# A change to a kernel

A Trainium2 kernel in raw Bass for eight cores. Each change is traced through the code before it is run; then its result is given, and at the end why.

## The inputs

From the reference program:

~~~python
kernel_name = 'mk_adj_resnorm_d2_adj_r2_e01957'
_drawn_inputs = setup_inputs
def setup_inputs(seed: int=0):
    np.random.seed(seed)
    _w = jnp.asarray
    def _rec_inputs():
        import jax
        import jax.numpy as jnp
        _gk = jax.random.key(seed)
        x = -0.0002928 + 1 * jax.random.normal(jax.random.fold_in(_gk, 1), (2048, 512), jnp.float32)
        _a = jax.random.bernoulli(jax.random.fold_in(_gk, 2), 0.000976562, (2048, 2048))
        _a = jnp.logical_or(_a, jnp.swapaxes(_a, -1, -2))
        _a = jnp.logical_or(_a, jnp.eye(2048, dtype=bool))
        _af = _a.astype(jnp.float32)
        adj = _af
        return (x, adj)
    x, adj = _rec_inputs()
    def _L0_gnn_setup():
        import jax, jax.numpy as jnp
        import numpy as np
        N = 2048
        D_IN = 512
        H = 16
        DH = D_IN // H
        ALPHA = 0.2
        MASK_VAL = -65500.0
        key = jax.random.key(seed)
        ks = jax.random.split(key, 7)
        x = jax.random.normal(ks[0], (N, D_IN), dtype=jnp.float32)
        adj = jax.random.randint(ks[1], (N, N), 0, 2).astype(jnp.float32)
        s = 1.0 / np.sqrt(D_IN)
        W_seq = jax.random.normal(ks[2], (D_IN, D_IN), dtype=jnp.float32) * s
        a1 = jax.random.normal(ks[3], (DH,), dtype=jnp.float32) / np.sqrt(DH)
        a2 = jax.random.normal(ks[4], (DH,), dtype=jnp.float32) / np.sqrt(DH)
        W_out = jax.random.normal(ks[5], (D_IN, D_IN), dtype=jnp.float32) * s
        b_out = jax.random.normal(ks[6], (D_IN,), dtype=jnp.float32) * 0.01
        return {'x': x, 'adj': adj, 'W_seq': W_seq, 'a1': a1, 'a2': a2, 'W_out': W_out, 'b_out': b_out}
    _L0_gnn_all = _L0_gnn_setup()
    _L0_gnn_in = {k: v for k, v in _L0_gnn_all.items() if k in ('W_seq', 'a1', 'a2', 'W_out', 'b_out')}
    del _L0_gnn_all
    def _L1_gnn_setup():
        import jax, jax.numpy as jnp
        import numpy as np
        N = 4096
        IN_FEATURES = 512
        OUT_FEATURES = 512
        key = jax.random.key(seed)
        k_x, k_adj, k_w, k_b = jax.random.split(key, 4)
        x = jax.random.normal(k_x, (N, IN_FEATURES), dtype=jnp.float32)
        adj = jax.random.uniform(k_adj, (N, N), dtype=jnp.float32)
        stdv = 1.0 / np.sqrt(OUT_FEATURES)
        weight = jax.random.uniform(k_w, (IN_FEATURES, OUT_FEATURES), dtype=jnp.float32, minval=-stdv, maxval=stdv)
        bias = jax.random.uniform(k_b, (OUT_FEATURES,), dtype=jnp.float32, minval=-stdv, maxval=stdv)
        return {'x': x, 'adj': adj, 'weight': weight, 'bias': bias}
    _L1_gnn_all = _L1_gnn_setup()
    _L1_gnn_in = {k: v for k, v in _L1_gnn_all.items() if k in ('weight', 'bias')}
    del _L1_gnn_all
    return {'x': x, 'adj': adj, 'L0_gnn_W_seq': _L0_gnn_in['W_seq'], 'L0_gnn_a1': _L0_gnn_in['a1'], 'L0_gnn_a2': _L0_gnn_in['a2'], 'L0_gnn_W_out': _L0_gnn_in['W_out'], 'L0_gnn_b_out': _L0_gnn_in['b_out'], 'L1_gnn_weight': _L1_gnn_in['weight'], 'L1_gnn_bias': _L1_gnn_in['bias']}
def setup_inputs(seed=0):
    import zlib
    import numpy as np
    out = dict(_drawn_inputs(seed))
    spreads = {}
    factors = {'L0_gnn_b_out': 3.896, 'L1_gnn_bias': 3.878}
    for name, (base, spread) in spreads.items():
        noise = np.random.default_rng([zlib.crc32(name.encode()), seed]).standard_normal(out[name].shape)
        drawn = base * np.exp(spread * noise) if base else spread * noise
        out[name] = jnp.asarray(drawn.astype(out[name].dtype))
    for name, factor in factors.items():
        out[name] = (out[name] * factor).astype(out[name].dtype)
    return out
~~~

## The kernel

This version passes the check below. Parts that the changes do not touch are left out, as marked.

~~~python
import numpy as np
import concourse.bass as bass
from concourse import mybir
from contextlib import ExitStack
P = 128
N = 2048
D = 512
H = 16
DH = D // H
T = N // P
KC = D // P
CORES = 8
# ... lines 13 to 15 left out
OTHER = T - OT
# ... lines 17 to 23 left out
BUFFERS = 4
ROW = N + K
ORDER = [0, LONG] + list(range(1, RT))
# ... lines 27 to 29 left out
HELPED = (SETS - 2, SETS - 1)
HELP = 3
AHEAD = 6
TABLE = D + 2 * H
BLOCK = 4
# ... lines 35 to 40 stand in the diff
NB = N // CB
C = DH + 1
# ... lines 43 to 45 left out
NCH = T // CH
# ... lines 47 to 51 left out
UP = 64.0
# ... lines 53 to 56 left out
WX = D + 2 * H
# ... lines 58 to 65 left out
class Room:
    def __init__(self, nc, ctx, stage, io):
        self.nc, self.ctx, self.stage, self.sems, self.again = nc, ctx, stage, io["sems"], io["again"]
    def sb(self, name, shape, dt):
        return self.ctx.enter_context(self.nc.sbuf_tensor(name, shape, dt))
    def pb(self, name, shape, dt):
        return self.ctx.enter_context(self.nc.psum_tensor(name, shape, dt))
    def sem(self, name):
        if (self.stage, name) not in self.sems:
            taken = self.again.pop() if self.again else self.nc.alloc_semaphore(f"{self.stage}_{name}")
            self.sems[self.stage, name] = taken
        return self.sems[self.stage, name]
class Kept:
    def __init__(self, nc, ctx, io):
        r = Room(nc, ctx, "kept", io)
        self.sc = r.sb("scores", [P, T, 2, H], fp32)
# ... lines 82 to 85 left out
        self.w16 = [[r.sb(f"w_{m}{w}", [P, KC, D], fp16) for w in ("h", "l")] for m in ("out", "gcn")]
# ... lines 87 to 89 left out
class Lists:
    def __init__(self, nc, ctx, io):
# ... lines 92 to 109 left out
        self.aux_listed_in = r.sem("aux_listed_in")
        self.long_edges_in = r.sem("long_edges_in")
# ... lines 112 to 118 stand in the diff
        self.rows_ended = [edges[:, u] for u in range(ROWS)]
        self.row_ends = edges[:, :, N:ROW]
        self.rest = edges[:, ROWS, 0:N]
        self.rest_ended = edges[:, ROWS]
        self.node = room[:, features + (ROWS + 1) * ROW:features + (ROWS + 1) * ROW + N]
def prepare(nc, kept, lists, io):
    with ExitStack() as ctx:
        r = Room(nc, ctx, "prepare", io)
        sb, pb, sem = r.sb, r.pb, r.sem
        sc = kept.sc
        xs, rows, idx = lists.xs, lists.rows, lists.idx
        xp = [sb(f"x{w}", [P, KC, 2, CB], fp16) for w in ("h", "l")]
        wf = sb("wf", [P, KC, D], fp32)
# ... lines 132 to 136 left out
        wp16 = [sb(f"w{w}", [P, KC, WX], fp16) for w in ("h", "l")]
        av = sb("av", [P, 2, DH], fp32)
        wa = sb("wa", [P, KC, 2 * H], fp32)
# ... lines 140 to 148 stand in the diff
        past = sb("past", [P, OTHER, RT - OT - 1], fp32)
        in_tile = sb("in_tile", [P, OTHER], fp32)
# ... lines 151 to 154 left out
        before = sb("before", [P, P], fp16)
# ... lines 156 to 174 left out
        long_sofar = sb("long_sofar", [P, RT + 1], fp16)
        long_far = sb("long_far", [P, RT], fp32)
# ... lines 177 to 183 stand in the diff
        counts = small[:, 0:OTHER + 1]
        listed_at = small[:, 16:16 + 2 * (RT - OT)].rearrange("p (q c) -> p q c", c=2)
        seen = small[:, 32:32 + OTHER]
# ... lines 187 to 190 left out
        x_loaded = [sem(f"x_loaded{b}") for b in range(NB)]
# ... lines 192 to 200 left out
        multiplied = sem("multiplied")
        wa_step = sem("wa_step")
# ... lines 203 to 215 stand in the diff
        rank_step = sem("rank_step")
        picked = sem("picked")
# ... lines 218 to 223 left out
        long_step = sem("long_step")
        long_counted = sem("long_counted")
# ... lines 226 to 237 stand in the diff
                return io[name].rearrange("(k p) n -> p k n", p=P)
            sp.dma_start(wf[:], split_rows("w_seq")).then_inc(w_loaded, 16)
# ... lines 240 to 248 left out
            sp.dma_start(w2f[0], split_rows("w_out")).then_inc(w2_loaded[0], 16)
            sp.wait_ge(w_split, KC // 2)
            sp.wait_ge(multiplied, 2 * KC)
            sp.dma_start(w2f[1], split_rows("w_gcn")).then_inc(w2_loaded[1], 16)
            sp.wait_ge(wa_step, KC)
            sp.dma_start(lists.aux[:, 0:OT, :], io["aux"][0:OWN, :].rearrange("(t p) n -> p t n", p=P)
# ... lines 255 to 266 stand in the diff
            nc.gpsimd.memset(warm[:, 0:1], 0.0).then_inc(warmed, 1)
# ... lines 268 to 298 left out
            for k in range(KC):
                for a in range(2):
                    nc.gpsimd.tensor_tensor(prod[k][:, a].rearrange("p (h d) -> p h d", h=H),
                                            wf[:, k].rearrange("p (h d) -> p h d", h=H),
# ... lines 303 to 311 left out
            for t in range(OT, RT):
# ... lines 313 to 319 stand in the diff
                                             ).then_inc(lists.aux_listed_in, 16)
        @block.scalar
        def _(act):
            def x_cut(b):
                act.wait_ge(x_loaded[b], 16)
# ... lines 325 to 345 stand in the diff
                    act.wait_ge(own_edges_in[t], 16)
                else:
                    act.wait_ge(edges_in[t % ROWS], 16 * ((t - OT) // ROWS + 1))
                    act.wait_ge(wa_step, KC)
                if t:
                    act.wait_ge(degreed, t)
                nc.scalar.activation(own16[:, t] if t < OT else junk, rows[t % ROWS], ACT.Copy,
                                     accum_out=degree[:, t:t + 1]).then_inc(degreed, 1)
            def w2_cut(m):
                act.wait_ge(w2_loaded[m], 16)
                nc.scalar.activation(kept.w16[m][0][:], w2f[m], ACT.Copy, scale=UP).then_inc(w2_high[m], 1)
# ... lines 357 to 359 left out
            for k in range(0, KC, 2):
                nc.scalar.activation(wp16[0][:, k:k + 2, 0:D], wf[:, k:k + 2], ACT.Copy, scale=UP).then_inc(w_high, 1)
# ... lines 362 to 407 stand in the diff
                                        ALU.add).then_inc(wa_step, 1)
# ... lines 409 to 414 left out
            for k in range(0, KC, 2):
                dve.wait_ge(w_high, k // 2 + 1)
                nc.vector.scalar_tensor_tensor(wp16[1][:, k:k + 2, 0:D], wf[:, k:k + 2], UP, wp16[0][:, k:k + 2, 0:D],
                                               ALU.mult, ALU.subtract).then_inc(w_split, 1)
            x_low(0)
# ... lines 420 to 425 stand in the diff
            dve.wait_ge(filled, 14)
            nc.vector.tensor_copy(flag16[:, 0:OTHER], flag[:]).then_inc(flag_step, 1)
# ... lines 428 to 433 stand in the diff
            nc.vector.tensor_scalar(lists.verdict[:, 0:1], counts[:, OTHER:OTHER + 1], float(LISTED), None, ALU.is_gt)
# ... lines 435 to 447 left out
                                    spread(ids[:][:, :, None, :], [P, OTHER, RT - OT, 2]), ALU.mult).then_inc(picked, 1)
# ... lines 449 to 456 stand in the diff
                                           ALU.is_equal, ALU.mult).then_inc(idx_step, 1)
# ... lines 458 to 463 left out
            nc.vector.tensor_copy(long_data[:, OT:RT, 0], listed_at[:, :, 0]).then_inc(idx_step, 1)
# ... lines 465 to 479 stand in the diff
            search(4)
# ... lines 481 to 518 left out
            nc.vector.tensor_scalar(lists.idx_s1[:, LONG:LONG + 1], long_pad[:], float(TABLE // H), None, ALU.mult)
            nc.vector.tensor_copy(lists.s1[:, 0:OT], sc[:, 0:OT, 0, :])
        @block.tensor
        def _(pe):
# ... lines 523 to 534 stand in the diff
                if t >= 2:
                    pe.wait_ge(tile_scored, t - 1)
                for k in range(KC):
                    for m, (x, w) in enumerate(PARTS):
                        last = nc.tensor.matmul(psc[t % 2][:], x_tile(x, k, t), wp16[w][:, k, D:WX],
                                                start=(k == 0 and m == 0), stop=(k == KC - 1 and m == 2))
                last.then_inc(scored, 1)
            def count_long():
                pe.wait_ge(long_step, 5)
                nc.tensor.matmul(long_counts, before[:], long16[:], start=True, stop=False)
                nc.tensor.matmul(long_counts, lists.ones16[:], long_sofar[:], start=False, stop=True).then_inc(long_counted, 1)
            def list_long():
                pe.wait_ge(long_picked, RT)
                for t in range(RT):
                    last = nc.tensor.matmul(long_at, long_picks[:, t, :], long_data[:, t, :], start=(t == 0),
                                            stop=(t == RT - 1))
                last.then_inc(long_listed, 1)
                for t in range(RT):
                    last = nc.tensor.transpose(plong[:, t, :], long_picks[:, t, :], kept.idb[:])
# ... lines 554 to 559 stand in the diff
                for t in range(OT):
# ... lines 561 to 590 stand in the diff
        r = Room(nc, ctx, "lists", io)
        sb, pb, sem = r.sb, r.pb, r.sem
        nodes, s1, idx = lists.nodes, lists.s1, lists.idx
        wh, wl = kept.w16[0]
# ... lines 595 to 627 left out
        pacc = [pb(f"pacc{u}", [P, D], fp32) for u in range(4)]
        ph = pb("ph", [P, 2, KC, P], fp16)
        pm = pb("pm", [P, D], fp32)
        pg = [pb(f"pg{u}", [P, 2, OWN], fp32) for u in range(2)]
# ... lines 632 to 683 left out
        x_split = sem("x_split")
# ... lines 685 to 706 left out
        def _(pool):
            def fetch(n):
                for k in range(edges_of(n)):
                    nc.gpsimd.indirect_dma_start(
                        nodes[:, n % BUFFERS, k, :], None, io["table"],
                        bass.IndirectOffsetOnAxis(ap=lists.edges[:, ORDER[n], k:k + 1], axis=0)
                    ).then_inc(nodes_in[n % BUFFERS], 16)
            def fetch_scores(n):
                if ORDER[n] >= OT:
                    nc.gpsimd.indirect_dma_start(
                        s1[:, ORDER[n], :], None, io["table"].rearrange("n (r h) -> (n r) h", h=H),
# ... lines 718 to 730 left out
            def weigh_last(n):
                pool.wait_ge(e_ready, n + 1)
                first, at = by_dve(n), (2 * HELP - 1) * HELPED.index(n)
                for k in range(first, K):
                    v = nodes[:, n % BUFFERS, k, 2 * H:TABLE].rearrange("p (h d) -> p h d", h=H)
                    nc.gpsimd.tensor_tensor(v, v, spread(el[:, n % 2, k, :][:, :, None], [P, H, DH]),
                                            ALU.mult).then_inc(last_weighed, 1)
                for j, k in enumerate(range(first + 1, K)):
                    pool.wait_ge(last_weighed, at + HELP + j)
                    total = nodes[:, n % BUFFERS, first, 2 * H:TABLE]
                    nc.gpsimd.tensor_tensor(total, total, nodes[:, n % BUFFERS, k, 2 * H:TABLE],
                                            ALU.add).then_inc(last_weighed, 1)
            for c, value in enumerate((EPS, -0.5, -1.0)):
# ... lines 744 to 761 left out
        def _(act):
# ... lines 763 to 765 left out
            def x1_high(t):
# ... lines 767 to 770 left out
                nc.scalar.activation(xp[:, u, 0], z[:, u], ACT.Identity, bias=shift[:, u], scale=rs[:, u]).then_inc(x1_ready, 1)
                if t < RT - 1:
                    nc.scalar.activation(x1(t), z[:, u], ACT.Identity, bias=shift[:, u], scale=rs[:, u]).then_inc(x1_ready, 1)
            def high(t):
# ... lines 775 to 778 left out
                nc.scalar.activation(hp[:, u, 0], ht[:, u], ACT.Copy).then_inc(h_high, 1)
            def elu_exp(t):
# ... lines 781 to 784 left out
                nc.scalar.activation(ye[:, u], y[:, u], ACT.Relu, scale=-1.0).then_inc(y_neg, 1)
                act.wait_ge(y_neg, t + 1)
                nc.scalar.activation(ye[:, u], ye[:, u], ACT.Exp, scale=-1.0).then_inc(y_exp, 1)
            def turned(t):
# ... lines 789 to 791 left out
                nc.scalar.activation(h_t[:, t % 2].rearrange("p w k n -> p (w k n)"),
                                     ph[:].rearrange("p w k n -> p (w k n)"), ACT.Copy).then_inc(h_out, 1)
            act.wait_ge(lists.aux_own_in, 16)
            act.wait_ge(lists.aux_listed_in, 16 * (RT - OT))
            nc.scalar.activation(lists.from_own[:], lists.al, ACT.Copy).then_inc(al_high, 1)
            edge_exp(0)
            for n in SLOTS:
                if n - 1 == ORDER.index(LONG):
                    act.wait_ge(den_ready, n)
                    nc.scalar.activation(den16[:, 0], den[:, LONG], ACT.Copy).then_inc(part_high, 1)
                    act.wait_ge(set_summed, n)
                    nc.scalar.activation(part[:, 0], bank(n - 1)[:], ACT.Copy).then_inc(part_high, 1)
# ... lines 804 to 820 left out
            for u in range(2):
# ... lines 822 to 825 left out
                nc.scalar.activation(kept.g16[0][:, 2 * u:2 * u + 2], pg[u][:], ACT.Copy).then_inc(sums_high, 1)
        @block.vector
        def _(dve):
# ... lines 829 to 846 left out
            def edge_low(n):
# ... lines 848 to 850 left out
                nc.vector.tensor_tensor(es[:, u, 0:c], ed[:, u, 0:c], spread(guard[:, s:s + 1, :], [P, c, H]),
                                        ALU.subtract).then_inc(e_low, 1)
# ... lines 853 to 861 left out
            def weigh(n, k):
                if k == 0:
                    dve.wait_ge(e_ready, n + 1)
                at = nodes[:, n % BUFFERS, k, 2 * H:TABLE].rearrange("p (h d) -> p h d", h=H)
                nc.vector.tensor_tensor(at, at, spread(el[:, n % 2, k, :][:, :, None], [P, H, DH]),
# ... lines 867 to 883 left out
            def h_low(t):
                dve.wait_ge(h_high, t + 1)
                nc.vector.tensor_tensor(hp[:, t % 2, 1], ht[:, t % 2], hp[:, t % 2, 0], ALU.subtract).then_inc(h_split, 1)
            def biased(t):
                dve.wait_ge(mixed, t + 1)
                nc.vector.scalar_tensor_tensor(y[:, t % 2], pm[:], 1.0 / UP, kept.bias[:, 0, :], ALU.mult,
# ... lines 890 to 911 left out
            def x_last(t):
                if t == RT - 1:
                    dve.wait_ge(rstd_ready, t + 1)
                    nc.vector.tensor_scalar(x1(t), z[:, t % 2], mv[:, t % 2, 0:1], rs[:, t % 2], ALU.subtract,
                                            ALU.mult).then_inc(x1_ready, 1)
            def x_low(t):
                dve.wait_ge(x1_ready, 2 * t + 2)
                nc.vector.tensor_tensor(xp[:, t % 2, 1], x1(t), xp[:, t % 2, 0], ALU.subtract).then_inc(x_split, 1)
# ... lines 920 to 934 left out
            def bound_scores():
                nc.vector.tensor_reduce(smax[:], kept.sc[:].rearrange("p t s h -> p (s h) t"), AX.X,
# ... lines 937 to 948 left out
            def part_low(n):
                dve.wait_ge(part_high, 1)
                nc.vector.tensor_tensor(den16[:, 1], den[:, LONG], den16[:, 0], ALU.subtract).then_inc(part_split, 1)
                dve.wait_ge(part_high, 2)
                nc.vector.tensor_tensor(part[:, 1], bank(n)[:], part[:, 0], ALU.subtract).then_inc(part_split, 1)
# ... lines 954 to 967 left out
            for n in SLOTS:
# ... lines 969 to 974 left out
                if n >= SETS:
# ... lines 976 to 985 left out
                    do(x_low, norm)
# ... lines 987 to 1011 left out
                do(x_low, norm)
# ... lines 1013 to 1017 left out
            for u in range(2):
                dve.wait_ge(sums_high, u + 1)
                nc.vector.tensor_tensor(kept.g16[1][:, 2 * u:2 * u + 2], pg[u][:], kept.g16[0][:, 2 * u:2 * u + 2],
                                        ALU.subtract)
        @block.tensor
        def _(pe):
            def sum_edges(n, ks):
                last = None
                for k in ks:
# ... lines 1027 to 1035 left out
                    last = nc.tensor.matmul(bank(n)[:], kept.idf[:], nodes[:, n % BUFFERS, k, 2 * H:TABLE], start=(k == 0),
                                            stop=(ORDER[n] == LONG and k == LONG_K - 1))
                return last
            def add_long(t):
                for w in range(2):
                    last = nc.tensor.matmul(bank(ORDER.index(t))[:], lists.long_row[:, t, :], part[:, w], start=False,
                                            stop=(w == 1))
                last.then_inc(summed, 1)
            def h_turn(t):
# ... lines 1045 to 1047 left out
                for w in range(2):
                    for k in range(KC):
                        last = nc.tensor.transpose(ph[:, w, k, :], hp[:, t % 2, w, k * P:(k + 1) * P], kept.idb[:])
                last.then_inc(h_turned, 1)
            def mix(t):
# ... lines 1053 to 1055 left out
                for k in range(KC):
                    for m, (x, w) in enumerate(PARTS):
                        last = nc.tensor.matmul(pm[:], h_t[:, t % 2, x, k, :], (wh, wl)[w][:, k, :],
                                                start=(k == 0 and m == 0), stop=(k == KC - 1 and m == 2))
                last.then_inc(mixed, 1)
            def gather(t):
                pe.wait_ge(x_split, t + 1)
                pe.wait_ge(al_high, 1)
                for k in range(KC):
                    for w in range(2):
                        last = nc.tensor.matmul(pg[k // 2][:, k % 2], xp[:, t % 2, w, k * P:(k + 1) * P],
                                                lists.from_own[:, t, :], start=(t == 0 and w == 0 and k % 2 == 0),
                                                stop=(t == RT - 1 and w == 1), skip_group_check=True)
                    if t == RT - 1 and k == 1:
                        last.then_inc(first_sums, 1)
                last.then_inc(gathered, 1)
# ... lines 1072 to 1080 left out
            for n in SLOTS:
                now = mixed_in(n)
                ks = [] if n >= SETS else range(edges_of(n) if n not in HELPED else by_dve(n) + 1)
                if n - 1 == ORDER.index(LONG):
# ... lines 1085 to 1087 left out
                    for t in range(RT):
                        for w in range(2):
                            last = nc.tensor.matmul(pden[:, t, :], lists.long_row[:, t, :], den16[:, w], start=(w == 0),
                                                    stop=(w == 1))
                    last.then_inc(den_summed, 1)
# ... lines 1093 to 1121 left out
class Dense:
    def __init__(self, nc, ctx, io):
        r = Room(nc, ctx, "dense", io)
        self.V = r.sb("V", [P, T, H, CW], fp16)
        self.adjT = r.sb("adjT", [P, RT, T, P], u8)
        self.S2 = r.sb("S2", [P, H, 2, T], fp32)
# ... lines 1128 to 1137 left out
def dense_values(nc, kept, ways, io):
    with ExitStack() as ctx:
        r = Room(nc, ctx, "dense_values", io)
        sb, pb, sem = r.sb, r.pb, r.sem
        V, S2, sc = ways.V, ways.S2, kept.sc
        xs = V[:].rearrange("p t h c -> p (t h c)")[:, 0:2 * KC * N].bitcast(fp32).rearrange("p (k n) -> p k n", k=KC)
        xp = [sb(f"dx{w}", [P, KC, N], fp16) for w in ("h", "l")]
        wf = sb("dwf", [P, KC, D], fp32)
        wp16 = [sb(f"dw{w}", [P, KC, D], fp16) for w in ("h", "l")]
        vt = sb("vt", [P, 2, H, 2, C], fp32)
        tt = sb("tt", [P, T, H], fp32)
        F = sb("F", [P, 2, T, H], fp32)
        s1r = sb("s1r", [H, N], fp32)
        psq = [pb(f"dpsq{u}", [P, D], fp32) for u in range(2)]
        pst = [pb(f"pst{b}", [H, CB], fp32) for b in range(NB)]
# ... lines 1153 to 1159 left out
        x_high = sem("x_high")
        x_split = sem("x_split")
# ... lines 1162 to 1169 left out
        def _(sp):
            sp.dma_start(wf[:], io["w_seq"].rearrange("(k p) n -> p k n", p=P)).then_inc(w_loaded, 16)
            for k in range(KC):
                sp.dma_start(xs[:, k, :], io["x_t"][k * P:(k + 1) * P, :]).then_inc(x_loaded[k], 16)
            sp.wait_ge(scores_out, NB)
# ... lines 1175 to 1177 left out
        def _(act):
            act.wait_ge(exp_in, 1)
            nc.scalar.activation(F[:, 0], tt[:], ACT.Exp).then_inc(exp_out, 1)
            nc.scalar.activation(F[:, 1], tt[:], ACT.Exp, scale=SLOPE).then_inc(exp_out, 1)
            act.wait_ge(w_loaded, 16)
            nc.scalar.activation(wp16[0][:], wf[:], ACT.Copy, scale=UP).then_inc(w_high, 1)
            for k in range(KC):
                act.wait_ge(x_loaded[k], 16)
                nc.scalar.activation(xp[0][:, k], xs[:, k], ACT.Copy).then_inc(x_high, 1)
            for t in range(T):
                act.wait_ge(scaled, 2 * t + 2)
                nc.scalar.activation(V[:, t, :, 0:CV], vt[:, t % 2].rearrange("p h a c -> p h (a c)"),
                                     ACT.Copy).then_inc(v_high, 1)
        @block.vector
        def _(dve):
            for b in range(NB):
                dve.wait_ge(scores_turned, b + 1)
                nc.vector.tensor_copy(s1r[:, b * CB:(b + 1) * CB], pst[b][:]).then_inc(scores_out, 1)
            nc.vector.tensor_tensor(tt[:], sc[:, :, 1, :], spread(kept.G[:, None, H:2 * H], [P, T, H]),
                                    ALU.subtract).then_inc(exp_in, 1)
            nc.vector.tensor_scalar(S2[:, :, 0, :], sc[:, :, 1, :].rearrange("p t h -> p h t"), -1.0, None, ALU.mult)
            nc.vector.tensor_scalar(S2[:, :, 1, :], sc[:, :, 1, :].rearrange("p t h -> p h t"), STEEP, None, ALU.mult)
            dve.wait_ge(w_high, 1)
            nc.vector.scalar_tensor_tensor(wp16[1][:], wf[:], UP, wp16[0][:], ALU.mult, ALU.subtract).then_inc(w_split, 1)
            for k in range(KC):
                dve.wait_ge(x_high, k + 1)
                nc.vector.tensor_tensor(xp[1][:, k], xs[:, k], xp[0][:, k], ALU.subtract).then_inc(x_split, 1)
            dve.wait_ge(exp_out, 2)
            for t in range(T + 1):
# ... lines 1207 to 1218 left out
                if t:
                    dve.wait_ge(v_high, t)
                    nc.vector.tensor_tensor(V[:, t - 1, :, CV:CW], vt[:, 1 - u].rearrange("p h a c -> p h (a c)"),
                                            V[:, t - 1, :, 0:CV], ALU.subtract).then_inc(v_split, 1)
        @block.tensor
        def _(pe):
            for b in range(NB):
                for t in range(BLOCK):
                    last = nc.tensor.transpose(pst[b][:, t * P:(t + 1) * P], sc[:, BLOCK * b + t, 0, :], kept.idf[:])
                last.then_inc(scores_turned, 1)
            pe.wait_ge(w_split, 1)
            pe.wait_ge(x_split, KC)
            for t in range(T):
                if t >= 2:
                    pe.wait_ge(scaled, 2 * t - 2)
                for k in range(KC):
                    for m, (x, w) in enumerate(PARTS):
                        last = nc.tensor.matmul(psq[t % 2][:], xp[x][:, k, t * P:(t + 1) * P], wp16[w][:, k, :],
                                                start=(k == 0 and m == 0), stop=(k == KC - 1 and m == 2))
                last.then_inc(projected, 1)
def dense_rows(nc, kept, ways, io, half):
    with ExitStack() as ctx:
        r = Room(nc, ctx, "dense_rows", io)
        sb, pb, sem = r.sb, r.pb, r.sem
        AB, adjT = ways.AB, ways.adjT
        at = sb(f"at{half}", [P, 2, N], fp32)
# ... lines 1245 to 1260 left out
        def _(sp):
# ... lines 1262 to 1266 left out
            for t in range(RT):
# ... lines 1268 to 1270 left out
                sp.dma_start(at[:, t % 2], io["adj"][n:n + P, :]).then_inc(edges_in[t % 2], 16)
            sp.wait_ge(heads_in, 32)
        @block.gpsimd
        def _(pool):
            pool.wait_ge(al_in, 16)
            nc.gpsimd.tensor_copy(ways.al[:], alf[:])
            for t in range(RT):
# ... lines 1278 to 1280 left out
                nc.gpsimd.tensor_copy(ab[:, t % 2], at[:, t % 2]).then_inc(edges_cast, 1)
        @block.scalar
        def _(act):
            act.wait_ge(row_step, 4)
            nc.scalar.activation(ea[:], ea[:], ACT.Exp).then_inc(row_exp, 1)
            for t in range(RT):
                for f in range(2):
                    act.wait_ge(edges_turned, 2 * t + f + 1)
                    nc.scalar.activation(adjT[:, t, f * (T // 2):(f + 1) * (T // 2), :], pat[f][:], ACT.Copy,
                                         scale=float(FP8_ONE)).then_inc(edges_out, 1)
        @block.vector
        def _(dve):
# ... lines 1293 to 1297 left out
            nc.vector.tensor_tensor(ea[:, :, 0], t1[:], lr[:], ALU.subtract).then_inc(row_step, 1)
            nc.vector.scalar_tensor_tensor(ea[:, :, 1], t1[:], SLOPE, lr[:], ALU.mult, ALU.subtract).then_inc(row_step, 1)
# ... lines 1300 to 1303 left out
        def _(pe):
            for t in range(RT):
                pe.wait_ge(edges_cast, t + 1)
                for f in range(2):
                    if t:
                        pe.wait_ge(edges_out, 2 * (t - 1) + f + 1)
                    for b in range(T // 2):
                        c = (f * (T // 2) + b) * P
                        last = nc.tensor.transpose(pat[f][:, b, :], ab[:, t % 2, c:c + P], kept.idb[:])
                    last.then_inc(edges_turned, 1)
def dense_way(nc, kept, io):
    sems, halves = io["sems"], ("dense_rows", "dense_attend", "dense_finish")
# ... lines 1316 to 1321 left out
        for half in range(HALVES):
# ... lines 1323 to 1327 left out
def dense_attend(nc, ways, io, half):
    with ExitStack() as ctx:
        r = Room(nc, ctx, "dense_attend", io)
        sb, pb, sem = r.sb, r.pb, r.sem
# ... lines 1332 to 1480 left out
def dense_finish(nc, kept, ways, io, half):
    with ExitStack() as ctx:
        r = Room(nc, ctx, "dense_finish", io)
        sb, pb, sem = r.sb, r.pb, r.sem
# ... lines 1485 to 1512 left out
        first = OT if half == 0 else 0
# ... lines 1514 to 1583 left out
        def _(dve):
# ... lines 1585 to 1609 left out
            def x_low(t):
                dve.wait_ge(x_high, t + 1)
                nc.vector.tensor_tensor(xp[:, t % 2, 1], x1(t), xp[:, t % 2, 0], ALU.subtract).then_inc(x_split, 1)
# ... lines 1613 to 1630 left out
        def _(pe):
            def h_turn(t):
# ... lines 1633 to 1635 left out
                for w in range(2):
                    for k in range(KC):
                        last = nc.tensor.transpose(ph[t % 2][:, w, k, :], hp[:, t % 2, w, k * P:(k + 1) * P], idb[:])
                last.then_inc(h_turned, 1)
            def mix(t):
# ... lines 1641 to 1643 left out
                for k in range(KC):
                    for m, (x, w) in enumerate(PARTS):
                        last = nc.tensor.matmul(pm[t % 2][:], h_t[:, t % 2, x, k, :], (wh, wl)[w][:, k, :],
                                                start=(k == 0 and m == 0), stop=(k == KC - 1 and m == 2))
                last.then_inc(mixed, 1)
            def gather(t):
                pe.wait_ge(x_split, t + 1)
                for k in range(KC):
                    for w in range(2):
                        last = nc.tensor.matmul(pg[k][:], xp[:, t % 2, w, k * P:(k + 1) * P], al[:, t, :],
# ... lines 1654 to 1661 left out
def write_own(nc, kept, io):
    with ExitStack() as ctx:
        r = Room(nc, ctx, "write", io)
        sb, pb, sem = r.sb, r.pb, r.sem
# ... lines 1666 to 1713 left out
        def _(pe):
            for t in range(OT):
                for k in range(KC):
                    for m, (x, w) in enumerate(PARTS):
                        last = nc.tensor.matmul(po[t][:], kept.g16[x][:, k, t * P:(t + 1) * P], (wh, wl)[w][:, k, :],
# ... lines 1719 to 1722 left out
def build_program():
# ... lines 1724 to 1726 left out
    io["table"] = nc.dram_tensor("table", [N, TABLE], fp32, kind="Internal").ap()
# ... lines 1728 to 1730 left out
        kept = Kept(nc, ctx, io)
# ... lines 1732 to 1742 left out
def kernel(x, adj, L0_gnn_W_seq, L0_gnn_a1, L0_gnn_a2, L0_gnn_W_out, L0_gnn_b_out, L1_gnn_weight, L1_gnn_bias):
# ... lines 1744 to 1746 left out
    shared = {"w_seq": L0_gnn_W_seq, "a12": np.concatenate([np.asarray(L0_gnn_a1), np.asarray(L0_gnn_a2)]),
              "w_out": L0_gnn_W_out, "w_gcn": L1_gnn_weight, "biases": np.tile(biases, (P, 1))}
# ... lines 1749 to 1759 left out
~~~

## The check

Each version is built for the chip and then run in the instruction-level simulator with its race detector on. The run must end, and the outputs must be finite and agree with the reference within bounds. A version can fail by a data race, a semaphore race, a deadlock, NaN or inf, wrong values, a read of memory that it has not written, or a refusal by the build. The simulator fills memory that was never written with NaN and refuses most reads of bytes that still belong to an earlier tile.

## Change 1, to the kernel above

~~~diff
--- before.py
+++ after.py
@@ -35,6 +35,8 @@
 STAGED = 8
 AUX = D + OWN
 GROUPS = [(0, 4), (4, 8), (8, 12), (12, 14), (14, 15), (15, 16)]
+PROJECTIONS = 4
+HALVED = (0, 1, 2)
 ROWS = 4
 LONG_ROW = 2
 CB = BLOCK * P
@@ -112,7 +114,8 @@
         features, held = KC * 2 * CB, BUFFERS * K * TABLE
         room = r.sb("room", [P, max(held, features + (ROWS + 1) * ROW + N)], fp32)
         self.nodes = room[:, 0:held].rearrange("p (u k c) -> p u k c", u=BUFFERS, k=K)
-        xs = room[:, 0:features].rearrange("p (u k n) -> p u k n", k=KC, u=2)
+        self.features = room[:, 0:features]
+        xs = self.features.rearrange("p (u k n) -> p u k n", k=KC, u=2)
         self.xs = [xs[:, 0], xs[:, 1], xs[:, 0], self.xr[:, OT:OT + KC]]
         edges = room[:, features:features + (ROWS + 1) * ROW].rearrange("p (u n) -> p u n", n=ROW)
         self.rows = [edges[:, u, 0:N] for u in range(ROWS)]
@@ -140,9 +143,13 @@
         own16 = sb("own16", [P, OT, N], fp16)
         w2f = (own16[:].rearrange("p t n -> p (t n)").bitcast(fp32).rearrange("p (k n) -> p k n", k=KC), wf[:])
         picks = sb("picks", [P, OTHER, P], fp16)
-        staged_room = sb("staged", [P, STAGED, TABLE], fp32)
-        staged_half = [staged_room[:, u:u + BLOCK] for u in range(0, STAGED, BLOCK)]
-        staged = [staged_room[:, u] for u in range(STAGED)]
+        early_staged = sb("staged", [P, STAGED, TABLE], fp32)
+        late_staged = lists.features[:, 0:(T - 1 - STAGED) * TABLE].rearrange("p (u c) -> p u c", c=TABLE)
+        last_staged = wf[:].rearrange("p k n -> p (k n)")[:, 0:TABLE].rearrange("p (u c) -> p u c", u=1)
+        def staged(first, end):
+            if first < STAGED:
+                return early_staged[:, first:end]
+            return late_staged[:, first - STAGED:end - STAGED] if first < T - 1 else last_staged
         ranks = sb("ranks", [P, P], fp16)
         tile_ends = sb("tile_ends", [P, RT - OT - 1], fp32)
         tile_ids = sb("tile_ids", [P, RT - OT], fp32)
@@ -177,7 +184,7 @@
         long_rank = sb("long_rank", [P, RT], fp32)
         long_picks = sb("long_picks", [P, RT, P], fp16)
         long_data = sb("long_data", [P, RT, 2], fp16)
-        psq = [pb(f"psq{u}", [P, D], fp32) for u in range(2)]
+        psq = [pb(f"psq{u}", [P, D], fp32) for u in range(PROJECTIONS)]
         psc = [pb(f"psc{u}", [P, 2 * H], fp32) for u in range(2)]
         small = pb("small", [P, BANK], fp32)
         plong = pb("plong", [P, RT, P], fp16)
@@ -203,13 +210,14 @@
         wa_high = sem("wa_high")
         wa_split = sem("wa_split")
         w2_high = [sem(f"w2_high{m}") for m in range(2)]
+        w2_split = sem("w2_split")
         x_high = sem("x_high")
         x_split = sem("x_split")
         projected = sem("projected")
         tile_staged = sem("tile_staged")
         scored = sem("scored")
         tile_scored = sem("tile_scored")
-        table_in = [sem(f"table_in{u}") for u in range(STAGED // BLOCK)]
+        table_in = sem("table_in")
         seen_counted = sem("seen_counted")
         flag_step = sem("flag_step")
         counted = sem("counted")
@@ -226,12 +234,14 @@
         long_picked = sem("long_picked")
         long_listed = sem("long_listed")
         long_turned = sem("long_turned")
+        def splits(blocks):
+            return blocks + len([b for b in HALVED if b < blocks])
         block = ctx.enter_context(nc.Block())
         @block.sync
         def _(sp):
             def load_x(b):
                 if b == 2:
-                    sp.wait_ge(x_split, 2)
+                    sp.wait_ge(x_split, splits(1))
                 sp.dma_start(xs[b], io["x_t"].rearrange("(k p) n -> p k n", p=P)[:, :, b * CB:(b + 1) * CB]
                              ).then_inc(x_loaded[b], 16)
             def split_rows(name):
@@ -255,12 +265,10 @@
                          ).then_inc(lists.aux_own_in, 16)
             table = io["table"].rearrange("(t p) c -> p t c", p=P)
             for first, end in GROUPS:
-                half, at = first // BLOCK % 2, first % BLOCK
                 sp.wait_ge(tile_staged, end)
                 sp.wait_ge(tile_scored, end)
-                sp.dma_start(table[:, first:end, :], staged_half[half][:, at:at + end - first]).then_inc(table_in[half], 16)
-            for half in range(2):
-                sp.wait_ge(table_in[half], 16 * len([g for g in GROUPS if g[0] // BLOCK % 2 == half]))
+                sp.dma_start(table[:, first:end, :], staged(first, end)).then_inc(table_in, 16)
+            sp.wait_ge(table_in, 16 * len(GROUPS))
             sp.wait_ge(bias_loaded, 16)
         @block.gpsimd
         def _(pool):
@@ -313,7 +321,7 @@
                 fetch_edges(t)
             pool.wait_ge(idx_ready, 2)
             pool.wait_ge(wa_step, KC)
-            pool.wait_ge(x_split, NB + 1)
+            pool.wait_ge(x_split, splits(NB))
             for t in range(OT, RT):
                 nc.gpsimd.indirect_dma_start(lists.aux[:, t, :], None, io["aux"],
                                              bass.IndirectOffsetOnAxis(ap=idx_aux[:, t:t + 1], axis=0)
@@ -325,21 +333,21 @@
                 if b >= 2:
                     act.wait_ge(projected, BLOCK * (b - 1))
                     act.wait_ge(scored, BLOCK * (b - 1))
-                for c in np.split(np.arange(CB), 2 if b == 0 else 1):
+                for c in np.split(np.arange(CB), 2 if b in HALVED else 1):
                     at = slice(c[0], c[-1] + 1)
                     nc.scalar.activation(xp[0][:, :, b % 2, at], xs[b][:, :, at], ACT.Copy).then_inc(x_high, 1)
             def stage(t):
                 act.wait_ge(projected, t + 1)
-                if t >= STAGED:
-                    act.wait_ge(table_in[t // BLOCK % 2], 16 * (t // STAGED))
-                nc.scalar.activation(staged[t % STAGED][:, 2 * H:TABLE], psq[t % 2][:], ACT.Copy, scale=1.0 / UP
+                if t == STAGED:
+                    act.wait_ge(x_split, splits(3))
+                if t == T - 1:
+                    act.wait_ge(w2_split, 2)
+                nc.scalar.activation(staged(t, t + 1)[:, 0, 2 * H:TABLE], psq[t % PROJECTIONS][:], ACT.Copy, scale=1.0 / UP
                                      ).then_inc(tile_staged, 1)
             def stage_scores(t):
                 act.wait_ge(scored, t + 1)
-                if t >= STAGED:
-                    act.wait_ge(table_in[t // BLOCK % 2], 16 * (t // STAGED))
                 nc.scalar.activation(sc[:, t].rearrange("p s h -> p (s h)"), psc[t % 2][:], ACT.Copy, scale=1.0 / UP)
-                nc.scalar.activation(staged[t % STAGED][:, 0:2 * H], psc[t % 2][:], ACT.Copy, scale=1.0 / UP
+                nc.scalar.activation(staged(t, t + 1)[:, 0, 0:2 * H], psc[t % 2][:], ACT.Copy, scale=1.0 / UP
                                      ).then_inc(tile_scored, 1)
             def count(t):
                 if t < OT:
@@ -362,46 +370,47 @@
             x_cut(0)
             count(0)
             count(1)
+            stage(0)
             x_cut(1)
-            for t in range(BLOCK):
+            for t in range(1, BLOCK):
                 stage(t)
             w2_cut(0)
+            for t in range(BLOCK, AHEAD):
+                stage(t)
             w2_cut(1)
             act.wait_ge(wa_step, KC)
             nc.scalar.activation(wp16[0][:, :, D:WX], wa[:], ACT.Copy, scale=UP).then_inc(wa_high, 1)
-            for t in range(BLOCK, AHEAD):
-                stage(t)
+            stage(AHEAD)
             for t in range(BLOCK):
                 stage_scores(t)
             x_cut(2)
             count(2)
-            stage(AHEAD)
-            count(3)
-            for t in range(AHEAD + 1, 2 * BLOCK):
-                stage(t)
+            stage(AHEAD + 1)
             for t in range(BLOCK, 2 * BLOCK):
                 stage_scores(t)
             x_cut(3)
-            count(4)
-            plan = {9: (count, 5), 11: (count, 6), 13: (count, 7)}
+            count(3)
+            plan = {9: 4, 10: 5, 12: 6, 13: 7}
             for t in range(2 * BLOCK, T):
                 stage(t)
                 stage_scores(t)
                 if t in plan:
-                    plan[t][0](plan[t][1])
+                    count(plan[t])
             act.wait_ge(long_turned, 1)
             nc.scalar.activation(lists.long_row[:], plong[:], ACT.Copy)
         @block.vector
         def _(dve):
-            def x_low(b):
-                for j, c in enumerate(np.split(np.arange(CB), 2 if b == 0 else 1)):
-                    at = slice(c[0], c[-1] + 1)
-                    dve.wait_ge(x_high, b + 2 if b else j + 1)
+            def x_low(b, parts=(0, 1)):
+                halves = np.split(np.arange(CB), 2 if b in HALVED else 1)
+                for j in parts[0:len(halves)]:
+                    at = slice(halves[j][0], halves[j][-1] + 1)
+                    dve.wait_ge(x_high, splits(b) + j + 1)
                     nc.vector.tensor_tensor(xp[1][:, :, b % 2, at], xs[b][:, :, at], xp[0][:, :, b % 2, at],
                                             ALU.subtract).then_inc(x_split, 1)
             def w2_low(m):
                 dve.wait_ge(w2_high[m], 1)
-                nc.vector.scalar_tensor_tensor(kept.w16[m][1][:], w2f[m], UP, kept.w16[m][0][:], ALU.mult, ALU.subtract)
+                nc.vector.scalar_tensor_tensor(kept.w16[m][1][:], w2f[m], UP, kept.w16[m][0][:], ALU.mult, ALU.subtract
+                                               ).then_inc(w2_split, 1)
             def wa_sum(k):
                 dve.wait_ge(multiplied, 2 * k + 2)
                 nc.vector.tensor_reduce(wa[:, k], prod[k].rearrange("p a (h d) -> p (a h) d", h=H), AX.X,
@@ -420,6 +429,7 @@
             dve.wait_ge(filled, 14)
             for t in range(OT):
                 search(t)
+            wa_sum(0)
             dve.wait_ge(seen_counted, 1)
             nc.vector.tensor_scalar(flag[:], seen, 0.0, None, ALU.is_gt).then_inc(flag_step, 1)
             dve.wait_ge(flag_step, 1)
@@ -428,6 +438,7 @@
             nc.vector.tensor_tensor_scan(sofar[:, 1:OTHER + 1], one_each[:], flag[:], 0.0, ALU.mult,
                                          ALU.add).then_inc(flag_step, 1)
             nc.vector.tensor_scalar(far[:], flag[:], -NEVER, NEVER, ALU.mult, ALU.add).then_inc(flag_step, 1)
+            x_low(1, (0,))
             dve.wait_ge(counted, 1)
             dve.wait_ge(flag_step, 4)
             nc.vector.tensor_tensor(rank[:], counts[:, 0:OTHER], far[:], ALU.add).then_inc(flag_step, 1)
@@ -449,8 +460,8 @@
             for t in range(OTHER):
                 nc.vector.tensor_scalar(picks[:, t, :], ranks[:], in_row[:, t:t + 1], None,
                                         ALU.is_equal).then_inc(picked, 1)
-            x_low(1)
-            wa_sum(0)
+            x_low(1, (1,))
+            wa_sum(1)
             dve.wait_ge(listing, 1)
             dve.wait_ge(consts_ready, 11)
             nc.vector.scalar_tensor_tensor(pad_row[:, OT:RT], listed_at[:, :, 1], 0.0, lists.elsewhere[:, OT:RT, 0],
@@ -465,15 +476,15 @@
             dve.wait_ge(idx_step, 3)
             nc.vector.tensor_scalar(lists.idx_s1[:, OT:RT], pad_row[:, OT:RT], float(TABLE // H), None, ALU.mult)
             nc.vector.tensor_tensor(idx_aux[:, OT:RT], listed_at[:, :, 0], pad[:, OT:RT], ALU.add).then_inc(idx_ready, 1)
-            for k in range(1, KC):
+            for k in range(2, KC):
                 wa_sum(k)
             dve.wait_ge(wa_high, 1)
             dve.wait_ge(wa_step, KC)
             nc.vector.scalar_tensor_tensor(wp16[1][:, :, D:WX], wa[:], UP, wp16[0][:, :, D:WX], ALU.mult,
                                            ALU.subtract).then_inc(wa_split, 1)
             w2_low(0)
+            x_low(2)
             w2_low(1)
-            x_low(2)
             search(2)
             search(3)
             x_low(3)
@@ -523,12 +534,13 @@
             def x_tile(x, k, t):
                 return xp[x][:, k, t // BLOCK % 2, t % BLOCK * P:(t % BLOCK + 1) * P]
             def project(t):
-                pe.wait_ge(x_split, t // BLOCK + 2 if t >= BLOCK // 2 else 1)
-                if t >= 2:
-                    pe.wait_ge(tile_staged, t - 1)
+                b = t // BLOCK
+                pe.wait_ge(x_split, splits(b) + 1 if b in HALVED and t % BLOCK < BLOCK // 2 else splits(b + 1))
+                if t >= PROJECTIONS:
+                    pe.wait_ge(tile_staged, t - PROJECTIONS + 1)
                 for k in range(KC):
                     for m, (x, w) in enumerate(PARTS):
-                        last = nc.tensor.matmul(psq[t % 2][:], x_tile(x, k, t), wp16[w][:, k, 0:D],
+                        last = nc.tensor.matmul(psq[t % PROJECTIONS][:], x_tile(x, k, t), wp16[w][:, k, 0:D],
                                                 start=(k == 0 and m == 0), stop=(k == KC - 1 and m == 2))
                 last.then_inc(projected, 1)
             def score(t):
@@ -554,6 +566,7 @@
                 last.then_inc(long_turned, 1)
             pe.wait_ge(w_split, KC // 2)
             project(0)
+            project(1)
             pe.wait_ge(filled, 14)
             pe.wait_ge(degreed, OT)
             for j in range(OTHER):
@@ -561,30 +574,31 @@
                     last = nc.tensor.matmul(seen[:, j:j + 1], own16[:, t, OWN + j * P:OWN + (j + 1) * P],
                                             lists.ones16[:, 0:1], start=(t == 0), stop=(t == OT - 1))
             last.then_inc(seen_counted, 1)
+            project(2)
             pe.wait_ge(consts_ready, 5)
             pe.wait_ge(flag_step, 3)
             nc.tensor.matmul(counts, before[:], flag16[:], start=True, stop=False)
             nc.tensor.matmul(counts, lists.ones16[:], sofar[:], start=False, stop=True).then_inc(counted, 1)
-            for t in range(1, BLOCK):
-                project(t)
+            project(3)
+            project(4)
             pe.wait_ge(picked, OTHER + 1)
             for t in range(OTHER):
                 last = nc.tensor.matmul(small[:, 16:16 + 2 * (RT - OT)], picks[:, t, :],
                                         tile_data[:, t].rearrange("p q c -> p (q c)"), start=(t == 0), stop=(t == OTHER - 1))
             last.then_inc(listing, 1)
-            for t in range(BLOCK, AHEAD):
+            for t in range(BLOCK + 1, AHEAD + 1):
                 project(t)
             pe.wait_ge(wa_split, 1)
             for t in range(BLOCK):
                 score(t)
-            for t in range(AHEAD, 2 * BLOCK):
-                project(t)
+            project(AHEAD + 1)
             for t in range(BLOCK, 2 * BLOCK):
                 score(t)
             for t in range(2 * BLOCK, T):
                 project(t)
                 score(t)
-            count_long()
+                if t == T - 2:
+                    count_long()
             list_long()
 def attend_lists(nc, kept, lists, io):
     with ExitStack() as ctx:
~~~

### Trace

1. The hunks in order.
   - Constants `PROJECTIONS = 4` and `HALVED = (0, 1, 2)`.
   - `self.features` names the first 4096 floats of `room`.
   - Staging: `early_staged` for tiles 0-7, `late_staged` in the features for 8-14, `last_staged` in `wf` for 15.
   - `psq` goes from two to four banks.
   - `w2_split` is new, and `table_in` becomes one semaphore.
   - `splits` is new; waits of SP and Pool on `x_split` use it.
   - ACT: `x_cut` is halved for b 0-2, the staging waits change, and stages and counts are reordered.
   - DVE: `x_low` takes parts; `wa_sum` and `x_low` move.
   - PE: thresholds and order of `project` change, and `count_long` moves to t = 14.

2. PSUM space. `psq` takes 4 banks of 2 KiB, `psc` 2, `small` 1. `plong` is [P, RT, P] fp16; `plan` counts to 7, so RT is 8 and it fills 8·128·2 = 2048 bytes, 1 bank. That totals 8 of 8. `pacc`, `ph`, `pm` and `pg` of `attend_lists` also total 8, so `Kept` holds none. Lines 187-190 are left out; the printed allocations fit exactly. SBUF does not grow: `early_staged` has the old `staged_room` shape.

3. Shapes. TABLE is 512+32 = 544. Late staging is (16-1-8)·544 = 3808 floats, within 4096. `wf` has 2048 floats, above 544. Group (8,12) gives late slots 0-3, (12,14) slots 4-5, (14,15) slot 6, and (15,16) `last_staged` of one slot. No group crosses a boundary. `staged(t, t + 1)[:, 0, ...]` leaves [P, columns], legal for ACT.

4. Split counts. `splits` gives 0, 2, 4, 6, 7 for 0 to 4 blocks. `x_cut` raises `x_high` by 2, 2, 2, 1. `x_low(b)` waits `splits(b) + j + 1`: 1, 2; then 3, 4; then 5, 6; then 7. DVE issues 0, 1 first half, 1 second half, 2, 3, so `x_split` runs in that order to 7. For b = 3, `parts[0:1]` leaves j = 0.

5. Does any projection read an unsplit half? Tiles 0, 1 wait for 1, and 2, 3 for 2. Tiles 4, 5 wait for 3, and 6, 7 for 4. Tiles 8, 9 wait for 5, 10, 11 for 6, and 12-15 for 7. Each half is 256 columns, two tiles. Every threshold covers its own columns in both parts, since `x_low` itself waits for `x_high`.

6. Reuse of `xp`. `x_cut(2)` overwrites slot 0 after `projected` 4 and `scored` 4; `x_cut(3)` overwrites slot 1 after 8 and 8. `x_low(2)` and `x_low(3)` follow those cuts through `x_high`.

7. The `psq` ring. `project(4)` waits `tile_staged` 1, which is `stage(0)` having emptied bank 0; `project(8)` waits 5, and `project(15)` waits 12, tile 11, the same bank 3. ACT takes the tiles in ascending order and the Trainium skill's PSUM page states that its queue is strict FIFO. The ring is guarded by whole bank.

8. Could `stage(8)` overwrite live `xs`? `xs[0]` and `xs[2]` are the first half of the features, `xs[1]` the second; `xs[3]` lies in `xr`. `if t == STAGED:` waits `splits(3)` = 6, so all DVE reads of blocks 0-2 have ended, and each followed its ACT read. The DMA of block 2 ended before `x_cut(2)`. Tiles 9-14 follow on ACT's queue, and `stage_scores(8)` follows `stage(8)`. Edge rows start at `features`, outside.

9. Is `wf` free at `stage(15)`? Its second content is w_gcn, loaded after `w_split` 2 and `multiplied` 8, which end the first readers. `w2_cut(1)` reads it, then `w2_low(1)` after `w2_high[1]`. `w2_split` has two increments, both by DVE, and the wait is for 2, so both readers are finished. No later load into `wf` is printed.

10. The removed waits on `table_in` guarded reuse of staging slots. Now each of the 16 tiles has its own place, so no reuse remains. Each table DMA still waits `tile_staged` and `tile_scored` to `end`. Six DMAs share one semaphore, but the only wait is for 96, the full total; the DMA page of the Trainium skill warns about partial counts, which are not used. SP's wait precedes the block's end, so `nodes` cannot overwrite the features under a DMA.

11. Pool's aux fetch waits `splits(NB)` = 7, the last `x_low`, whose source is in `xr`. SP's wait before block 2 is still 2, both halves of block 0.

12. Deadlock, first stretch. `project(0)` needs `x_split` 1, from ACT's first half and DVE. ACT does counts 0 and 1, `stage(0)`, `x_cut(1)`. PE's `seen` needs `degreed` 2, already ahead of `stage(0)` on ACT. DVE's `wa_sum(0)` needs `multiplied` 2 from Pool; Pool's lines before its products are partly left out, and no printed wait there depends on DVE's later work. Then flags reach 3, PE counts, and DVE's `x_low(1, (0,))` finds `x_high` 3, since `x_cut(1)` needs only `stage(0)` and its own load, `x_loaded[1]`.

13. Middle stretch. `stage(3)` needs `project(3)`, after `counted`. `project(4)` needs `x_split` 3. `stage(5)` needs `project(5)`, behind `listing`, which needs DVE's picks; these need no later ACT work in the printed lines. `w2_cut(1)` needs `multiplied` 8, then ACT awaits `wa_step` 4, which DVE reaches before awaiting `wa_high`. `project(6)` needs `x_split` 4 and `tile_staged` 3, both earlier. Scores 0-3 lead to `x_cut(2)`, which releases `x_low(2)` and then `w2_low(1)`. No cycle appears.

14. Last stretch. `count_long` follows `score(14)` and awaits `long_step` 5. ACT's `count(7)` follows tile 13, so it does not need tile 15. Does DVE need anything behind PE's wait? `x_low(3)` needs `x_cut(3)`, after score 7, and `count(3)` to `count(7)` need only tiles up to 13. DVE's lines 481-518 are left out; the printed lines show no need of tile 15. `project(15)`'s `tile_staged` 12 is earlier too.

15. Accumulation and neighbours. `project(2)` sits between complete groups and writes another bank than `small`; `count_long` between projections likewise. The moved `wa_sum(0)` and `wa_sum(1)` keep ascending order, so `wa_step` still totals 4, and each waits for its own products. `count(3)` and later still wait on their edges and prior `degreed`.

16. Weighing: no fault was found. The riskiest new access is staging into `features` under `xs`, closed by `act.wait_ge(x_split, splits(3))`; tile 15 in `wf` is closed by `act.wait_ge(w2_split, 2)`. What remains is the left-out Pool and DVE order and the full PSUM. The forecast is a pass.

Verdict before the run: it passes the check (chance of passing: 86 in 100).

### Result

The version passed the check. It also gave the right result on a Trainium2 chip.

## Why change 1 passed

A near version failed with a data race:

~~~text
PsumBankConflict: PSUM bank conflict (core 0): Activation READ(psc0) and the earlier PE WRITE(psc0) both use PSUM bank 4, partitions 0-31, and nothing orders them: the earlier instruction is PE instruction #164 and engine Activation is only synchronized with PE instructions through #140.
Prior Instruction I-618 :  PE Matmult out=[dt.float32@psc0_set+32:[[64, 128], [1, 32]]] in=[dt.float16@wh_set+2144:[[2176, 128], [1, 32]], dt.float16@xl_set+3328:[[4096, 128], [1, 128]]] start_tensor_calc=False stop_tensor_calc=True tile_size=(128, 128) tile_position=(0, 0)  update:S[prepare_scored]++1
[cut]
~~~

From that version to this one:

~~~diff
--- before.py
+++ after.py
@@ -186,6 +186,5 @@
         long_data = sb("long_data", [P, RT, 2], fp16)
         psq = [pb(f"psq{u}", [P, D], fp32) for u in range(PROJECTIONS)]
-        score_banks = [pb(f"psc{u}", [P, 2, 2 * H], fp32) for u in range(2)]
-        psc = [score_banks[u % 2][:, u // 2] for u in range(PROJECTIONS)]
+        psc = [pb(f"psc{u}", [P, 2 * H], fp32) for u in range(2)]
         small = pb("small", [P, BANK], fp32)
         plong = pb("plong", [P, RT, P], fp16)
@@ -348,6 +347,6 @@
             def stage_scores(t):
                 act.wait_ge(scored, t + 1)
-                nc.scalar.activation(sc[:, t].rearrange("p s h -> p (s h)"), psc[t % PROJECTIONS], ACT.Copy, scale=1.0 / UP)
-                nc.scalar.activation(staged(t, t + 1)[:, 0, 0:2 * H], psc[t % PROJECTIONS], ACT.Copy, scale=1.0 / UP
+                nc.scalar.activation(sc[:, t].rearrange("p s h -> p (s h)"), psc[t % 2][:], ACT.Copy, scale=1.0 / UP)
+                nc.scalar.activation(staged(t, t + 1)[:, 0, 0:2 * H], psc[t % 2][:], ACT.Copy, scale=1.0 / UP
                                      ).then_inc(tile_scored, 1)
             def count(t):
@@ -546,9 +545,9 @@
                 last.then_inc(projected, 1)
             def score(t):
-                if t >= PROJECTIONS:
-                    pe.wait_ge(tile_scored, t - PROJECTIONS + 1)
+                if t >= 2:
+                    pe.wait_ge(tile_scored, t - 1)
                 for k in range(KC):
                     for m, (x, w) in enumerate(PARTS):
-                        last = nc.tensor.matmul(psc[t % PROJECTIONS], x_tile(x, k, t), wp16[w][:, k, D:WX],
+                        last = nc.tensor.matmul(psc[t % 2][:], x_tile(x, k, t), wp16[w][:, k, D:WX],
                                                 start=(k == 0 and m == 0), stop=(k == KC - 1 and m == 2))
                 last.then_inc(scored, 1)
~~~

The place most easily broken is a PSUM bank that PE refills while ACT still reads it. In this version each of the two score slots has a bank to itself: `psc = [pb(f"psc{u}", [P, 2 * H], fp32) for u in range(2)]`, and `score(t)` opens with `if t >= 2:` and `pe.wait_ge(tile_scored, t - 1)`. PE touches bank t % 2 only after ACT's second read of tile t - 2, the one that increments `tile_scored`. `project` does the same over four banks with `tile_staged, t - PROJECTIONS + 1`.

The near version kept four score slots in two banks and waited `tile_scored, t - PROJECTIONS + 1`. Tile 2 then shared the bank of `psc0` with tile 0, at another column, and `score(2)` did not wait for `tile_scored`. The message shows this: PE writes `psc0_set+32`, the second slot, while ACT reads `psc0`, both in bank 4, and ACT is synchronized with PE only through #140. Disjoint columns do not help: the PSUM page of the Trainium skill makes any two engines on one bank and quadrant collide, and asks for a guard by bank.

Staging into `features` and `wf` holds through `splits(3)` and `w2_split` 2.

The trace in hindsight. The forecast was right. Step 7 decided the bank question for `psq`, "guarded by whole bank"; the trace did not trace the same question for `psc`, where the near version broke, and step 2 only counted its two banks. Steps 8 and 9 closed the staging reuse. In step 2, "so `Kept` holds none" holds although allocations of `Kept` are left out: the `attend_lists` tensors printed take 4 + 1 + 1 + 2 banks, all 8, while `kept` is still in use, and the version before the change was built and passed with them. Steps 12 to 14 rested on left-out Pool and DVE lines; the result settles their deadlock doubt and the full PSUM of step 2.

To carry over. When a change deepens a PSUM ring, check that the producer's wait reaches the last tile that used the same bank, not only the same slot, because two slots in one bank and quadrant still collide between PE and ACT.
